# A change to a kernel

A Trainium2 kernel in Tile for eight cores. Each change is traced through the code before it is run; then its result is given, and at the end why.

## The inputs

From the reference program:

~~~python
kernel_name = 'mk_xattn_ffn_d1_seqx_r2_db2d44'
~~~

The reference program's inputs, by name, type and shape, before any split over the cores:

~~~text
x: bfloat16 [32, 512, 512]
ctx_1024: bfloat16 [32, 512, 512]
L0_xattn_Wq: bfloat16 [512, 512]
L0_xattn_bq: bfloat16 [512]
L0_xattn_Wk: bfloat16 [512, 512]
L0_xattn_bk: bfloat16 [512]
L0_xattn_Wv: bfloat16 [512, 512]
L0_xattn_bv: bfloat16 [512]
L0_ffn_gate_weight: bfloat16 [8, 512]
L0_ffn_ln_gamma: bfloat16 [512]
L0_ffn_ln_beta: bfloat16 [512]
L0_ffn_wi: bfloat16 [8, 512, 2048]
L0_ffn_wo: bfloat16 [8, 2048, 512]
L0_ffn_conf_w1: bfloat16 [256, 512]
L0_ffn_conf_b1: bfloat16 [256]
L0_ffn_conf_w2: bfloat16 [1, 256]
L0_ffn_conf_b2: bfloat16 [1]
L0_ffn_comp_w: bfloat16 [1, 512]
L0_ffn_comp_b: bfloat16 [1]
~~~

## The kernel

This version passes the check below. Parts that the changes do not touch are left out, as marked.

~~~python
import numpy as np
import ml_dtypes
import concourse.bass as bass
import concourse.tile as tile
from concourse import mybir
BF = mybir.dt.bfloat16
F32 = mybir.dt.float32
I32 = mybir.dt.int32
U32 = mybir.dt.uint32
U16 = mybir.dt.uint16
ALU = mybir.AluOpType
ACTF = mybir.ActivationFunctionType
AX = mybir.AxisListType
GROUPS = [list(range(8))]
S = 512
D = 512
NB = 4
RW = 516
EPS = 1e-5
OOB = 65535.0
def input_shard_spec():
    sh = ("core_a", "core_b", "hbm")
    return {
        "x": (sh, None, None),
        "ctx_1024": (sh, None, None),
        "L0_ffn_wi": (sh, None, None),
        "L0_ffn_wo": (sh, None, None),
    }
def _consts():
    lam = np.arange(S) / S
    alpha = float(np.clip(1.0 * (1.0 + 0.5 * (1.5 - 2.0) / 2.0), 0.1, 3.0))
    beta = 2 * 1 + 1 - 2 * 1.5
    wave = np.sin(alpha * lam) * np.cos(-2.0 * lam + beta * lam**2)
    sg = lambda z: 1.0 / (1.0 + np.exp(-z))
    b = lambda z: 0.9 * 0.5 + 0.1 * sg(z)
    ms = 0.4 * b(0.7) + 0.3 * b(0.8) + 0.3 * b(0.6)
    k = np.arange(S)
    kf = (k.astype(np.float32) + np.float32(1e-10)).astype(np.float64)
    G = np.exp(1j * 1.5 * np.arctan(np.log(kf))) ** 3
    Gs = (G + np.conj(G[(-k) % S])) / 2
    p = np.arange(128)
    tok = np.zeros((4, 128), np.int64)
# ... lines 43 to 63 stand in the diff
    spec[1] = spec[3] = sgn.reshape(-1)
    wavef = (1 + 0.1 * wave)[tok].T
    return dict(F=Fm, Inv=Inv, spec=spec, wavef=wavef, ms=ms,
                gdc=float(Gs[0].real) / S, gny=float(Gs[256].real) / S, tok=tok)
def _bf(a):
    return np.ascontiguousarray(np.asarray(a, np.float64).astype(np.float32).astype(ml_dtypes.bfloat16))
def _f32(a):
    return np.ascontiguousarray(np.asarray(a, np.float32))
def kernel(tc: tile.TileContext, ins: dict, outs: list) -> None:
    nc = tc.nc
    C = _consts()
    ins = {k: v[tuple(slice(None) for _ in v.shape)] for k, v in ins.items()}
    out = outs[0][:, :, :].rearrange("b s d -> (b s) d")
    F_d = nc.inline_tensor(_bf(C["F"]), "cF")
    Inv_d = nc.inline_tensor(_bf(C["Inv"]), "cInv")
    spec_d = nc.inline_tensor(_bf(C["spec"]), "cSpec")
    wav_d = nc.inline_tensor(_f32(C["wavef"]), "cWav")
    id_d = nc.inline_tensor(_bf(np.eye(128)), "cId")
    tri = np.zeros((128, 256))
    tri[:, :128] = np.triu(np.ones((128, 128)), 1)
    tri[:, 128:] = 1.0
    tri_d = nc.inline_tensor(_bf(tri), "cTri")
    io = np.zeros((128, 64 + 128))
    io[:, :64] = np.arange(64)
    io[:, 64:] = np.arange(128)
    io_d = nc.inline_tensor(_bf(io), "cIota")
    vals = np.zeros((8, 128, 3, 16))
    rmask = np.zeros((8, 1, 8))
    for r in range(8):
        for i in range(4):
            for j in range(4):
                n = C["tok"][j]
# ... lines 96 to 98 left out
        rmask[r, 0, :r] = 1.0
    vals_d = nc.inline_tensor(_bf(vals), "cVals")
    rmask_d = nc.inline_tensor(_f32(rmask), "cRmask")
    e8 = np.tile(np.concatenate([np.arange(8) * 8.0, 8.0 - np.arange(8)]), (128, 1))
    e8_d = nc.inline_tensor(_f32(e8), "cE8")
    allg = nc.dram_tensor("allg", [NB * 8 * 512, RW], U16)
    from contextlib import ExitStack
    with ExitStack() as st:
        cp = st.enter_context(tc.sbuf_pool(name="cp", bufs=1))
# ... lines 108 to 261 stand in the diff
            G.tensor_tensor(spv[:, :, :, 0], spv[:, :, :, 0], biasf[:], ALU.add)
            def ham(o, a, bb):
                t = wk.tile([128, 4, 4, 2], F32, name="hamt")
                G.tensor_tensor(t[:], a.unsqueeze(2).broadcast_to([128, 4, 4, 2]), bb.unsqueeze(1).broadcast_to([128, 4, 4, 2]), ALU.mult)
                terms = [
                    [(0, 0, 1), (1, 1, -1), (2, 2, -1), (3, 3, -1)],
                    [(0, 1, 1), (1, 0, 1), (2, 3, 1), (3, 2, -1)],
                    [(0, 2, 1), (1, 3, -1), (2, 0, 1), (3, 1, 1)],
                    [(0, 3, 1), (1, 2, 1), (2, 1, -1), (3, 0, 1)],
                ]
                for c4, ts in enumerate(terms):
                    cur = t[:, ts[0][0], ts[0][1], :]
                    for (i, j, sg_) in ts[1:]:
                        G.tensor_tensor(o[:, c4, :], cur, t[:, i, j, :], ALU.add if sg_ > 0 else ALU.subtract)
                        cur = o[:, c4, :]
            hq = wk.tile([128, 4, 2], F32, name="hq")
            ham(hq, spv[:, 0], spv[:, 1])
            hp = wk.tile([128, 4, 2], F32, name="hp")
            ham(hp, hq[:], spv[:, 2])
            G.tensor_scalar(hp[:, :, 0], hp[:, :, 0], C["gdc"], None, ALU.mult)
            G.tensor_scalar(hp[:, :, 1], hp[:, :, 1], C["gny"], None, ALU.mult)
# ... lines 283 to 380 stand in the diff
                    allg[b * 4096:(b + 1) * 4096, :].rearrange("(r h p l) w -> r p h (l w)", r=8, h=2, l=2),
                    rowu[:].rearrange("p (h l) w -> p h (l w)", h=2),
# ... lines 383 to 399 stand in the diff
            V.tensor_tensor(lg[:], zs[:, :, 0:8], zs[:, :, 8:16], ALU.add)
            V.tensor_tensor(lg[:], lg[:], bc(ab[:, 0, :]), ALU.mult)
            t2 = wk.tile([128, 4, 8], F32, name="t2")
            V.tensor_tensor(t2[:], bc(ab[:, 1, :]), bc1(ST[:, 0:8]), ALU.mult)
            V.tensor_tensor(lg[:], lg[:], t2[:], ALU.add)
            V.tensor_tensor(lg[:], lg[:], bc1(ST[:, 8:16]), ALU.add)
            mx = small("mx")
            V.reduce_max(mx[:], lg[:], AX.X)
# ... lines 408 to 420 stand in the diff
        SPf = one.tile([128, 9, 8], BF, name="SPf")
# ... lines 422 to 428 stand in the diff
        cnt = one.tile([1, 8], F32, name="cnt")
        V.tensor_copy(cnt[:], rp[0:1, 64:72])
        cntall = one.tile([1, 8, 8], F32, name="cntall")
        with tc.collective(replica_groups=GROUPS, shared_outs=[cntall[:]], sems=1, stream="small") as cc:
            inc = cc.remote_dma_broadcast_einops(cntall[:], cnt[:], remote_sem=cc.sems[0], repeat="R p f -> S p R f")
            cc.wait_inc(cc.sems[0], inc, acquire=[cntall[:]])
        cm = one.tile([1, 8, 8], F32, name="cm")
# ... lines 436 to 445 stand in the diff
        V.tensor_tensor(rk[:, :, 0, :], rpv, offb, ALU.add)
        V.tensor_tensor(rk[:, :, 1, :], rk[:, :, 0, :], ohv[:, :, 0, :], ALU.add)
        ohf = OH[:].rearrange("p b j e -> p (b j) e")
        rk2 = one.tile([128, 16, 8], F32, name="rk2")
        V.tensor_tensor(rk2[:], rk[:].rearrange("p g l e -> p (g l) e"), ohf, ALU.mult)
        rks = one.tile([128, 16], F32, name="rks")
        V.reduce_sum(rks[:], rk2[:], AX.X)
        V.tensor_tensor(rk2[:], ohf, e8c[:, 0:8].unsqueeze(1).broadcast_to([128, 16, 8]), ALU.mult)
        er = one.tile([128, 16], F32, name="er")
        V.reduce_sum(er[:], rk2[:], AX.X)
        nk = one.tile([128, 16], F32, name="nk")
        V.tensor_scalar(nk[:], rks[:], 1023.5, 200.0, ALU.is_ge, ALU.mult)
        V.tensor_tensor(er[:], er[:], nk[:], ALU.add)
        rki = one.tile([128, 16], I32, name="rki")
        V.tensor_copy(rki[:], rks[:])
        hii = one.tile([128, 16], I32, name="hii")
        V.tensor_scalar(hii[:], rki[:], 7, None, ALU.logical_shift_right)
        loi = one.tile([128, 16], I32, name="loi")
        V.tensor_scalar(loi[:], rki[:], 127, None, ALU.bitwise_and)
        hif = one.tile([128, 16], F32, name="hif")
        V.tensor_copy(hif[:], hii[:])
        hib = one.tile([128, 16], BF, name="hib")
# ... lines 468 to 484 stand in the diff
            V.tensor_copy(tb[:, v, :], tps[:])
        tball = one.tile([8, 8, 512], BF, name="tball")
# ... lines 487 to 498 stand in the diff
        for w in range(2):
            V.scalar_tensor_tensor(gi[:, w, :], iv[:, w, :], 128.0, iv[:, 2, :], ALU.mult, ALU.add)
        V.tensor_scalar(gi[:], gi[:], -1.0, 0.0, ALU.add, ALU.max)
        V.tensor_tensor(gi[:, 1, :], gi[:, 1, :], emp[:], ALU.add)
        gidx = one.tile([128, 8], I32, name="gidx")
        V.tensor_copy(gidx[:], gi[:, 0, :])
        sidx = one.tile([128, 8], I32, name="sidx")
# ... lines 506 to 511 stand in the diff
        for blk in range(NBLK):
            rows = []
            tokT = wk.tile([128, 4, NT], BF, name="tokT")
            for t in range(TPB):
                gt = blk * TPB + t
                rw = wk.tile([128, RW], U16, name="rw", bufs=8)
                G.indirect_dma_start(out=rw[:], out_offset=None, in_=allg[:, :], in_offset=bass.IndirectOffsetOnAxis(ap=gidx[:, gt:gt + 1].bitcast(U32), axis=0))
                rows.append(rw)
# ... lines 520 to 526 stand in the diff
                    V.tensor_scalar(tokT[:, c, t * 128:(t + 1) * 128], ps[:, c * 128:(c + 1) * 128], gb[:, 0, c:c + 1], gb[:, 1, c:c + 1], ALU.mult, ALU.add)
            hT = wk.tile([128, 16, NT], BF, name="hT", bufs=1)
            for ic in range(16):
                ps = pm.tile([128, 512], F32, name="mm")
                for c in range(4):
                    T.matmul(ps[:, 0:NT], wi_s[:, c, ic * 128:(ic + 1) * 128], tokT[:, c, :], start=(c == 0), stop=(c == 3))
                A.activation(hT[:, ic, :], ps[:, 0:NT], ACTF.Gelu)
            for hf in range(TPB // 2):
                fin = wk.tile([128, 2, 514], U16, name="fin")
                for t2 in range(2):
                    t = hf * 2 + t2
                    gt = blk * TPB + t
                    ps = pm.tile([128, 512], F32, name="mm")
                    for ic in range(16):
                        T.matmul(ps[:], hT[:, ic, t * 128:(t + 1) * 128], wo_s[:, ic, :], start=(ic == 0), stop=(ic == 15))
                    V.scalar_tensor_tensor(fin[:, t2, 0:512].bitcast(BF), ps[:], iv[:, 3, gt:gt + 1], rows[t][:, 0:512].bitcast(BF), ALU.mult, ALU.add)
                    V.tensor_copy(fin[:, t2, 512:514].bitcast(I32), sidx[:, gt:gt + 1])
                frx = wk.tile([128, 8, 2, 514], U16, name="frx")
                with tc.collective(replica_groups=GROUPS, shared_outs=[frx[:]], sems=1, stream="big") as cc:
                    inc = cc.remote_dma_broadcast_einops(frx[:].rearrange("p r t w -> p r (t w)"), fin[:].rearrange("p t w -> p (t w)"), remote_sem=cc.sems[0], repeat="R p f -> S p R f")
                    cc.wait_inc(cc.sems[0], inc, acquire=[frx[:]])
                for t2 in range(2):
                    for e in range(8):
                        si = G.indirect_dma_start(out=out, out_offset=bass.IndirectOffsetOnAxis(ap=frx[:, e, t2, 512:514].bitcast(U32), axis=0), in_=frx[:, e, t2, 0:512].bitcast(BF), in_offset=None, bounds_check=16383, oob_is_err=False)
                        tc.declare_no_dep(si.ins, group="scat", reason="every token row is written by one scatter")
                        tc.add_to_no_dep_group("scat", si.ins)
~~~

## The check

Each version is built for the chip and then run in the instruction-level simulator with its race detector on. The run must end, and the outputs must be finite and agree with the reference within bounds. A version can fail by a data race, a semaphore race, a deadlock, NaN or inf, wrong values, a read of memory that it has not written, or a refusal by the build. The simulator fills memory that was never written with NaN and refuses most reads of bytes that still belong to an earlier tile. Tile gives a tile its slot at its first write; tiles of one tag take their slots in the order in which the code first writes them, while other ready work may be reordered; a deadlock over slots is found when the kernel is built. The race detector takes semaphore waits and drains, with what follows from them, as order. Queue order serves between TensorE's matmuls and transposes, except in the row-tile case below; on another engine it does not order a compute instruction's write after an earlier compute instruction's read, whatever the distance. It also counts as data races, when nothing orders them, two engines on one PSUM bank and 32-partition quadrant, reads included; two matmuls from different row tiles of one tiling mode into one bank and quadrant; and two Pool instructions in which different Q7 cores both read or both write the same 16 partitions, the cores being counted from each operand's start partition. A wait on an engine's compute instruction covers its earlier compute instructions. Most reads of SBUF or PSUM bytes last written under another tensor's name are refused, padding included.

## Change 1, to the kernel above

~~~diff
--- before.py
+++ after.py
@@ -43,21 +43,26 @@
     for h in range(2):
         for l in range(2):
             tok[h * 2 + l] = h * 256 + p * 2 + l
-    kk = np.arange(256)
-    Fm = np.zeros((128, 4, 512))
+    Fm = np.zeros((128, 2, 2, 256))
+    for l in range(2):
+        n = p * 2 + l
+        for par in range(2):
+            ang = 2 * np.pi * np.outer(n, 2 * np.arange(128) + par) / S
+            Fm[:, l, par, :128] = np.cos(ang)
+            im = -np.sin(ang)
+            if par == 0:
+                im[:, 0] = np.where(n % 2 == 0, 1.0, -1.0)
+            Fm[:, l, par, 128:] = im
     Inv = np.zeros((128, 4, 512))
-    for j in range(4):
-        ang = 2 * np.pi * np.outer(tok[j], kk) / S
-        Fm[:, j, :256] = np.cos(ang)
-        im = -np.sin(ang)
-        im[:, 0] = np.where(tok[j] % 2 == 0, 1.0, -1.0)
-        Fm[:, j, 256:] = im
-        E = np.exp(2j * np.pi * np.outer(kk, tok[j]) / S) * (2.0 / S * Gs[:256])[:, None]
-        E[0] = 0
-        E = E * (ms * ms * 0.5)
-        for fc in range(2):
-            Inv[:, fc, j * 128:(j + 1) * 128] = E[fc * 128:(fc + 1) * 128].real
-            Inv[:, 2 + fc, j * 128:(j + 1) * 128] = -E[fc * 128:(fc + 1) * 128].imag
+    for fc in range(2):
+        fr = 2 * np.arange(128) + fc
+        for j in range(4):
+            E = np.exp(2j * np.pi * np.outer(fr, tok[j]) / S) * (2.0 / S * Gs[fr])[:, None]
+            if fc == 0:
+                E[0] = 0
+            E = E * (ms * ms * 0.5)
+            Inv[:, fc, j * 128:(j + 1) * 128] = E.real
+            Inv[:, 2 + fc, j * 128:(j + 1) * 128] = -E.imag
     sgn = np.where(tok % 2 == 0, 1.0, -1.0)
     spec = np.zeros((4, 512))
     spec[0] = spec[2] = 1.0
@@ -108,154 +113,177 @@
         one = st.enter_context(tc.sbuf_pool(name="one", bufs=1))
         wst = ExitStack()
         wk = wst.enter_context(tc.sbuf_pool(name="wk", bufs=2))
-        pm = st.enter_context(tc.psum_pool(name="pm", bufs=4))
-        pt = st.enter_context(tc.psum_pool(name="pt", bufs=2))
-        psm = st.enter_context(tc.psum_pool(name="psm", bufs=1))
+        pm = st.enter_context(tc.psum_pool(name="pm", bufs=3))
+        px = st.enter_context(tc.psum_pool(name="px", bufs=5))
+        def pxt(shape):
+            t = px.tile([128, 512], F32, name="x1")
+            n = int(np.prod(shape[1:]))
+            return t[0:shape[0], 0:n]
         V, A, T, G, SY = nc.vector, nc.scalar, nc.tensor, nc.gpsimd, nc.sync
         pid = nc.sync.partition_id()
         def load(name, shape, dt, src):
             t = cp.tile(shape, dt, name=name)
             SY.dma_start(out=t[:], in_=src)
             return t
+        xt_all, mt_all = [], [None] * NB
+        for b in range(NB):
+            xt_all.append(cp.tile([128, 4, 512], BF, name="xt%d" % b))
+        def load_mt(eng, b):
+            mt_all[b] = wk.tile([128, 4, 512], BF, name="mt", bufs=2)
+            ld(eng, mt_all[b], "ctx_1024", b)
+        def ld(eng, t, name, b):
+            eng.dma_start(out=t[:].rearrange("p (h l) d -> p h (l d)", h=2), in_=ins[name][b].rearrange("(h p l) d -> p h (l d)", h=2, l=2))
+        load_mt(SY, 0)
+        ld(A, xt_all[0], "x", 0)
+        Fc = load("Fc", [128, 2, 2, 256], BF, F_d[:, :, :, :])
         ident = load("ident", [128, 128], BF, id_d[:, :])
-        Fc = load("Fc", [128, 4, 512], BF, F_d[:, :, :])
-        Wr = []
-        for n in ("q", "k", "v"):
-            t = one.tile([128, 4, 512], BF, name="Wr" + n)
+        Wr = [None] * 3
+        for i, n in ((1, "k"), (2, "v"), (0, "q")):
+            t = wk.tile([128, 4, 512], BF, name="E", bufs=3)
             A.dma_start(out=t[:], in_=ins["L0_xattn_W" + n].rearrange("(c p) i -> p c i", p=128))
-            Wr.append(t)
-        Invc = load("Invc", [128, 4, 512], BF, Inv_d[:, :, :])
-        specc = load("specc", [4, 512], BF, spec_d[:, :])
+            Wr[i] = t
         wav = load("wav", [128, 4], F32, wav_d[:, :])
-        tric = load("tric", [128, 256], BF, tri_d[:, :])
-        ioc = load("ioc", [128, 192], BF, io_d[:, :])
-        e8c = load("e8c", [128, 16], F32, e8_d[:, :])
-        valc = load("valc", [128, 3, 16], BF, vals_d[bass.ds(pid, 1), :, :, :].rearrange("o p v c -> (o p) v c"))
-        rmc = load("rmc", [1, 8], F32, rmask_d[bass.ds(pid, 1), :, :].rearrange("o p c -> (o p) c"))
         biasr = cp.tile([128, 3, 4], BF, name="biasr")
         for i, n in enumerate(("q", "k", "v")):
             SY.dma_start(out=biasr[:, i, :], in_=ins["L0_xattn_b" + n].rearrange("(c p) -> p c", p=128), allow_slow_non_contiguous=True)
+        for b in range(1, NB):
+            ld(SY, xt_all[b], "x", b)
+            if b == 1:
+                load_mt(A, 1)
+                Invc = load("Invc", [128, 4, 512], BF, Inv_d[:, :, :])
+                specc = load("specc", [4, 512], BF, spec_d[:, :])
+        tric = load("tric", [128, 256], BF, tri_d[:, :])
+        gater = cp.tile([8, 512], BF, name="gater")
+        SY.dma_start(out=gater[:], in_=ins["L0_ffn_gate_weight"][:, :])
         gbr = cp.tile([128, 2, 4], BF, name="gbr")
         SY.dma_start(out=gbr[:, 0, :], in_=ins["L0_ffn_ln_gamma"].rearrange("(c p) -> p c", p=128), allow_slow_non_contiguous=True)
         SY.dma_start(out=gbr[:, 1, :], in_=ins["L0_ffn_ln_beta"].rearrange("(c p) -> p c", p=128), allow_slow_non_contiguous=True)
-        gater = cp.tile([8, 512], BF, name="gater")
-        SY.dma_start(out=gater[:], in_=ins["L0_ffn_gate_weight"][:, :])
+        e8c = load("e8c", [128, 16], F32, e8_d[:, :])
+        ioc = load("ioc", [128, 192], BF, io_d[:, :])
+        valc = load("valc", [128, 3, 16], BF, vals_d[bass.ds(pid, 1), :, :, :].rearrange("o p v c -> (o p) v c"))
+        rmc = load("rmc", [1, 8], F32, rmask_d[bass.ds(pid, 1), :, :].rearrange("o p c -> (o p) c"))
         biasf = cp.tile([128, 3, 4], F32, name="biasf")
         V.tensor_scalar(biasf[:], biasr[:], 512.0, None, ALU.mult)
         gb = cp.tile([128, 2, 4], F32, name="gb")
         V.tensor_copy(gb[:], gbr[:])
-        mhalf = cp.tile([128, 4], F32, name="mhalf")
+        mhalf = cp.tile([128, 16], F32, name="mhalf")
         V.memset(mhalf[:], -0.5)
-        phalf = cp.tile([128, 4], F32, name="phalf")
-        V.memset(phalf[:], 0.5)
-        ebase = cp.tile([128, 4], F32, name="ebase")
+        ebase = cp.tile([128, 16], F32, name="ebase")
         V.memset(ebase[:], float(np.e))
         ones1 = cp.tile([1, 128], F32, name="ones1")
         V.memset(ones1[:], 1.0)
-        WT = []
-        for i in range(3):
+        def wtrans(i):
             wt = cp.tile([128, 4, 512], BF, name="WT%d" % i)
+            wn = cp.tile([128, 4, 512], BF, name="WN%d" % i)
             for ic in range(4):
-                ps = pt.tile([128, 512], BF, name="tp")
+                ps = pm.tile([128, 512], F32, name="mm")
+                pb = ps[:, 0:256].bitcast(BF)
                 for oc in range(4):
-                    T.transpose(ps[:, oc * 128:(oc + 1) * 128], Wr[i][:, oc, ic * 128:(ic + 1) * 128], ident[:])
-                A.copy(wt[:, ic, :], ps[:])
-            WT.append(wt)
-        gG = cp.tile([128, 4, 16], BF, name="gG")
-        ST = cp.tile([128, 16], F32, name="ST")
-        ps = pt.tile([128, 512], BF, name="tp")
-        for c in range(4):
-            T.transpose(ps[:, c * 128:c * 128 + 8], gater[:, c * 128:(c + 1) * 128], ident[0:8, 0:8])
-        gT = cp.tile([128, 4, 8], F32, name="gT")
-        V.tensor_copy(gT[:], ps[:].rearrange("p (c k) -> p c k", c=4)[:, :, 0:8])
-        gf = cp.tile([128, 2, 4, 8], F32, name="gf")
-        for w in range(2):
-            V.tensor_tensor(gf[:, w], gT[:], gb[:, w, :].unsqueeze(2).broadcast_to([128, 4, 8]), ALU.mult)
-        ghl = cp.tile([128, 2, 2, 4, 8], BF, name="ghl")
-        V.tensor_copy(ghl[:, 0], gf[:])
-        V.tensor_tensor(ghl[:, 1], gf[:], ghl[:, 0], ALU.subtract)
-        V.tensor_copy(gG[:, :, 0:8], ghl[:, 0, 0])
-        V.tensor_copy(gG[:, :, 8:16], ghl[:, 1, 0])
-        pss = psm.tile([128, 16], F32, name="sm")
-        for w in range(2):
-            n = 0
-            for hl in range(2):
-                for c in range(4):
-                    T.matmul(pss[:, w * 8:(w + 1) * 8], tric[:, 128:256], ghl[:, hl, w, c, :], start=(n == 0), stop=(n == 7))
-                    n += 1
-        V.tensor_copy(ST[:], pss[:])
+                    T.transpose(pb[:, oc * 128:(oc + 1) * 128], Wr[i][:, oc, ic * 128:(ic + 1) * 128], ident[:])
+                A.copy(wt[:, ic, :], pb)
+                G.tensor_copy(wn[:, ic, :], wt[:, ic, :])
+                G.tensor_scalar(wn[:, ic, 256:384], wt[:, ic, 256:384], -1.0, None, ALU.mult)
+            return wt, wn
         wi_s = cp.tile([128, 4, 2048], BF, name="wi_s")
-        wo_s = cp.tile([128, 16, 512], BF, name="wo_s")
         OH = cp.tile([128, 4, 4, 8], BF, name="OH")
-        RKI = cp.tile([128, 4, 4], F32, name="RKI")
         WG = cp.tile([128, 4, 4], F32, name="WG")
-        def stats(src_list, tag):
-            bs = wk.tile([128, 4, 6], F32, name="bs" + tag)
-            mv = wk.tile([128, 4, 2], F32, name="mv" + tag)
+        MV = cp.tile([128, 16, 2], F32, name="MV")
+        SGm = cp.tile([128, 16], F32, name="SGm")
+        NBm = cp.tile([128, 16], F32, name="NBm")
+        qts = [None] * NB
+        def xstats(b):
+            bs = wk.tile([128, 4, 6], F32, name="bsx")
             for j in range(4):
-                V.bn_stats(bs[:, j, :], src_list[j])
+                V.bn_stats(bs[:, j, :], xt_all[b][:, j, :])
             for j in range(4):
-                V.bn_aggr(mv[:, j, :], bs[:, j, :])
-            r = wk.tile([128, 4], F32, name="r" + tag)
-            G.tensor_scalar(r[:], mv[:, :, 1], EPS, None, ALU.add)
-            G.tensor_tensor(r[:], r[:], mhalf[:], ALU.pow)
-            return mv, r
-        def small(name):
-            return wk.tile([128, 4], F32, name=name)
-        for b in range(NB):
-            xt = wk.tile([128, 4, 512], BF, name="xt")
-            mt = wk.tile([128, 4, 512], BF, name="mt")
-            SY.dma_start(out=xt[:].rearrange("p (h l) d -> p h (l d)", h=2), in_=ins["x"][b].rearrange("(h p l) d -> p h (l d)", h=2, l=2))
-            A.dma_start(out=mt[:].rearrange("p (h l) d -> p h (l d)", h=2), in_=ins["ctx_1024"][b].rearrange("(h p l) d -> p h (l d)", h=2, l=2))
-            if b == 1:
-                SY.dma_start(out=wi_s[:], in_=ins["L0_ffn_wi"].rearrange("o (c p) i -> (o p) c i", p=128))
-                A.dma_start(out=wo_s[:], in_=ins["L0_ffn_wo"].rearrange("o (c p) i -> (o p) c i", p=128))
-            mv, r = stats([xt[:, j, :] for j in range(4)], "x")
-            n2 = small("n2")
-            G.tensor_tensor(n2[:], r[:], r[:], ALU.mult)
-            G.tensor_tensor(n2[:], n2[:], mv[:, :, 1], ALU.mult)
-            G.tensor_scalar(n2[:], n2[:], 512.0, None, ALU.mult)
-            G.tensor_tensor(n2[:], n2[:], phalf[:], ALU.pow)
-            G.tensor_scalar(n2[:], n2[:], -1.0, None, ALU.mult)
-            sg = small("sg")
-            G.tensor_tensor(sg[:], ebase[:], n2[:], ALU.pow)
-            G.tensor_scalar(sg[:], sg[:], 1.0, None, ALU.add)
-            V.reciprocal(sg[:], sg[:])
-            om = small("om")
+                V.bn_aggr(MV[:, b * 4 + j, :], bs[:, j, :])
+        def xchain(eng, b0, b1):
+            n = (b1 - b0) * 4
+            sl = slice(b0 * 4, b1 * 4)
+            mean, var = MV[:, sl, 0], MV[:, sl, 1]
+            def t(name):
+                return one.tile([128, n], F32, name="%s_%d" % (name, b0))
+            r, n2, om = t("xr"), t("xn"), t("xo")
+            G.tensor_scalar(r[:], var, EPS, None, ALU.add)
+            G.tensor_tensor(r[:], r[:], mhalf[:, 0:n], ALU.pow)
+            eng.tensor_tensor(n2[:], r[:], r[:], ALU.mult)
+            eng.tensor_tensor(n2[:], n2[:], var, ALU.mult)
+            eng.tensor_scalar(n2[:], n2[:], 512.0, None, ALU.mult)
+            eng.tensor_scalar(om[:], n2[:], 1e-30, None, ALU.add)
+            G.tensor_tensor(om[:], om[:], mhalf[:, 0:n], ALU.pow)
+            eng.tensor_tensor(n2[:], om[:], n2[:], ALU.mult)
+            eng.tensor_scalar(n2[:], n2[:], -1.0, None, ALU.mult)
+            G.tensor_tensor(om[:], ebase[:, 0:n], n2[:], ALU.pow)
+            eng.tensor_scalar(om[:], om[:], 1.0, None, ALU.add)
+            V.reciprocal(om[:], om[:])
+            sg = SGm[:, sl]
+            eng.tensor_scalar(sg, om[:], -3.9, None, ALU.mult)
             for _ in range(10):
-                G.tensor_scalar(om[:], sg[:], -1.0, 1.0, ALU.mult, ALU.add)
-                G.tensor_scalar(sg[:], sg[:], 3.9, None, ALU.mult)
-                G.tensor_tensor(sg[:], sg[:], om[:], ALU.mult)
-            G.tensor_scalar(sg[:], sg[:], 0.1, 0.95, ALU.mult, ALU.add)
-            G.tensor_tensor(sg[:], sg[:], wav[:], ALU.mult)
-            G.tensor_tensor(sg[:], sg[:], r[:], ALU.mult)
-            nb = small("nb")
-            G.tensor_tensor(nb[:], sg[:], mv[:, :, 0], ALU.mult)
-            G.tensor_scalar(nb[:], nb[:], -1.0, None, ALU.mult)
-            qt = wk.tile([128, 4, 512], BF, name="qt", bufs=1)
+                if eng is V:
+                    V.scalar_tensor_tensor(sg, sg, 3.9, sg, ALU.add, ALU.mult)
+                else:
+                    G.tensor_scalar(om[:], sg, 3.9, None, ALU.add)
+                    G.tensor_tensor(sg, sg, om[:], ALU.mult)
+            eng.tensor_scalar(sg, sg, -0.1 / 3.9, 0.95, ALU.mult, ALU.add)
+            wv_ = wav[:].unsqueeze(1).broadcast_to([128, b1 - b0, 4])
+            sg3 = sg.rearrange("p (b j) -> p b j", j=4)
+            eng.tensor_tensor(sg3, sg3, wv_, ALU.mult)
+            eng.tensor_tensor(sg, sg, r[:], ALU.mult)
+            eng.tensor_tensor(NBm[:, sl], sg, mean, ALU.mult)
+            eng.tensor_scalar(NBm[:, sl], NBm[:, sl], -1.0, None, ALU.mult)
+        def qapply(eng, b):
+            qt = wk.tile([128, 4, 512], BF, name="qt", bufs=2)
             for j in range(4):
-                V.tensor_scalar(qt[:, j, :], xt[:, j, :], sg[:, j:j + 1], nb[:, j:j + 1], ALU.mult, ALU.add)
-            AT = []
-            lo = wk.tile([128, 2, 4, 4], BF, name="lo")
-            for s, src in enumerate((mt, qt)):
-                at = wk.tile([128, 4, 512], BF, name="at%d" % s)
-                for c in range(4):
+                n = b * 4 + j
+                eng.tensor_scalar(qt[:, j, :], xt_all[b][:, j, :], SGm[:, n:n + 1], NBm[:, n:n + 1], ALU.mult, ALU.add)
+            qts[b] = qt
+        def fold(src):
+            f = wk.tile([128, 2, 512], BF, name="fold", bufs=1)
+            V.tensor_tensor(f[:], src[:, 0:2, :], src[:, 2:4, :], ALU.subtract)
+            V.tensor_tensor(src[:, 0:2, :], src[:, 0:2, :], src[:, 2:4, :], ALU.add)
+            V.tensor_copy(src[:, 2:4, :], f[:])
+        def dft(src, s, lo):
+            at = wk.tile([128, 4, 512], BF, name="at%d" % s)
+            for c in range(4):
+                ps = pm.tile([128, 512], F32, name="mm")
+                pv = ps[:].rearrange("p (r f k) -> p r f k", r=2, f=2)
+                for par in range(2):
+                    for l in range(2):
+                        T.matmul(pv[:, :, par, :], src[:, par * 2 + l, c * 128:(c + 1) * 128], Fc[:, l, par, :], start=(l == 0), stop=(l == 1))
+                A.copy(at[:, c, :], ps[:])
+                V.tensor_copy(lo[:, s, c, 0:2], at[:, c, 0:512:256])
+                V.tensor_tensor(lo[:, s, c, 2:4], ps[:, 0:512:256], at[:, c, 0:512:256], ALU.subtract)
+            return at
+        def proj(o, src):
+            E = wk.tile([128, 4, 2, 2, 128], BF, name="E", bufs=3)
+            for ri in range(2):
+                for fc in range(2):
                     ps = pm.tile([128, 512], F32, name="mm")
-                    for j in range(4):
-                        T.matmul(ps[:], src[:, j, c * 128:(c + 1) * 128], Fc[:, j, :], start=(j == 0), stop=(j == 3))
-                    A.copy(at[:, c, :], ps[:])
-                    V.tensor_copy(lo[:, s, c, 0:2], at[:, c, 0:512:256])
-                    V.tensor_tensor(lo[:, s, c, 2:4], ps[:, 0:512:256], at[:, c, 0:512:256], ALU.subtract)
-                AT.append(at)
-            ATm, ATq = AT
-            sp = psm.tile([128, 48], F32, name="sm")
+                    f0 = ri * 256 + fc * 128
+                    for c in range(4):
+                        T.matmul(ps[:], src[:, c, f0:f0 + 128], WT[o][ri][:, c, :], start=(c == 0), stop=(c == 3))
+                    A.copy(E[:, :, ri, fc, :], ps[:].rearrange("p (c k) -> p c k", c=4))
+            e = E[:].rearrange("p c r f k -> p c r (f k)")
+            m = wk.tile([128, 8, 256], BF, name="M%d" % o)
+            er0, er1 = e[:, 0:4:2, 0, :], e[:, 1:4:2, 0, :]
+            ei0, ei1 = e[:, 0:4:2, 1, :], e[:, 1:4:2, 1, :]
+            V.tensor_tensor(m[:, 0:4:3, :], er0, ei1, ALU.subtract)
+            V.tensor_tensor(m[:, 1:5:3, :], ei0, er1, ALU.add)
+            V.tensor_tensor(m[:, 6, :], e[:, 0, 0, :], e[:, 1, 1, :], ALU.add)
+            V.tensor_tensor(m[:, 5, :], e[:, 2, 0, :], e[:, 3, 1, :], ALU.add)
+            V.tensor_tensor(m[:, 7, :], e[:, 0, 1, :], e[:, 1, 0, :], ALU.subtract)
+            V.tensor_tensor(m[:, 2, :], e[:, 2, 1, :], e[:, 3, 0, :], ALU.subtract)
+            return m
+        def spec_path(lo):
+            spt = px.tile([128, 512], F32, name="x1")
+            sp = spt[:, 0:48]
             for o in range(3):
                 s = 1 if o == 0 else 0
                 for c4 in range(4):
                     for c in range(4):
-                        T.matmul(sp[:, (o * 4 + c4) * 4:(o * 4 + c4 + 1) * 4], WT[o][:, c, c4 * 128:(c4 + 1) * 128], lo[:, s, c, :], start=(c == 0), stop=(c == 3))
+                        T.matmul(sp[:, (o * 4 + c4) * 4:(o * 4 + c4 + 1) * 4], WT[o][0][:, c, c4 * 128:(c4 + 1) * 128], lo[:, s, c, :], start=(c == 0), stop=(c == 3))
             spx = wk.tile([128, 3, 4, 4], F32, name="spx")
-            V.tensor_copy(spx[:], sp[:].rearrange("p (o c k) -> p o c k", o=3, c=4))
+            A.copy(spx[:], sp.rearrange("p (o c k) -> p o c k", o=3, c=4))
             spv = wk.tile([128, 3, 4, 2], F32, name="spv")
             G.tensor_tensor(spv[:], spx[:, :, :, 0:2], spx[:, :, :, 2:4], ALU.add)
             G.tensor_scalar(spv[:, 1:3], spv[:, 1:3], C["ms"], None, ALU.mult)
@@ -283,98 +311,88 @@
             hl = wk.tile([128, 4, 4], BF, name="hl")
             G.tensor_copy(hl[:, :, 0:2], hp[:])
             G.tensor_tensor(hl[:, :, 2:4], hp[:], hl[:, :, 0:2], ALU.subtract)
-            spr_ps = psm.tile([4, 512], F32, name="sm2")
+            return hl
+        def front(b):
+            lo = wk.tile([128, 2, 4, 4], BF, name="lo")
+            atm = dft(mt_all[b], 0, lo)
+            mk = proj(1, atm)
+            mv_ = proj(2, atm)
+            atq = dft(qts[b], 1, lo)
+            mq = proj(0, atq)
+            return mq, mk, mv_, lo
+        def matprod(a, bm):
+            t = wk.tile([128, 2, 2, 2, 1024], BF, name="T", bufs=1)
+            av = a[:].rearrange("p (i l r) k -> p i l r k", i=2, l=2)
+            bv = bm[:].rearrange("p (l q) k -> p l q k", l=2)
+            for p in range(2):
+                for l in range(2):
+                    V.tensor_tensor(t[:, p, l].rearrange("p i (q k) -> p i q k", q=4),
+                                    av[:, :, l, p, :].unsqueeze(2).broadcast_to([128, 2, 4, 256]),
+                                    bv[:, l].unsqueeze(1).broadcast_to([128, 2, 4, 256]), ALU.mult)
+            tf = t[:].rearrange("p r l i k -> p r l (i k)")
+            u = tf[:, :, 0]
+            for p in range(2):
+                V.tensor_tensor(u[:, p], tf[:, p, 0], tf[:, p, 1], ALU.add)
+            c = wk.tile([128, 8, 256], BF, name="C", bufs=1)
+            uv = u.rearrange("p r (e s k) -> p r e s k", e=4, s=2)
+            V.tensor_tensor(c[:, 0:8:2, :], uv[:, 0, :, 0], uv[:, 1, :, 1], ALU.subtract)
+            V.tensor_tensor(c[:, 1:8:2, :], uv[:, 0, :, 1], uv[:, 1, :, 0], ALU.add)
+            return c
+        def products(mq, mk, mv_):
+            c1 = matprod(mq, mk)
+            c2 = matprod(c1, mv_)
+            cv = c2[:].rearrange("p (e r) (f k) -> p e r f k", e=4, f=2)
+            P = wk.tile([128, 2, 2, 4, 128], BF, name="P", bufs=1)
+            V.tensor_tensor(P[:, :, :, 0, :], cv[:, 0], cv[:, 3], ALU.add)
+            V.tensor_tensor(P[:, :, :, 3, :], cv[:, 2], cv[:, 1], ALU.subtract)
+            V.tensor_tensor(P[:, 0, :, 1, :], cv[:, 0, 1], cv[:, 3, 1], ALU.subtract)
+            V.tensor_tensor(P[:, 1, :, 1, :], cv[:, 3, 0], cv[:, 0, 0], ALU.subtract)
+            V.tensor_tensor(P[:, 0, :, 2, :], cv[:, 1, 1], cv[:, 2, 1], ALU.add)
+            V.scalar_tensor_tensor(P[:, 1, :, 2, :], cv[:, 1, 0], -1.0, cv[:, 2, 0], ALU.mult, ALU.subtract)
+            return P
+        def small(name):
+            return wk.tile([128, 4], F32, name=name)
+        def back(b, P, hl):
+            spt = px.tile([128, 512], F32, name="x1")
             for c4 in range(4):
-                T.matmul(spr_ps[:, c4 * 128:(c4 + 1) * 128], hl[:, c4, :], ident[:], start=True, stop=True)
+                T.matmul(spt[0:4, c4 * 128:(c4 + 1) * 128], hl[:, c4, :], ident[:], start=True, stop=True)
             spr = wk.tile([4, 512], BF, name="spr")
-            V.tensor_copy(spr[:], spr_ps[:])
-            M = []
-            for o in range(3):
-                src = ATq if o == 0 else ATm
-                E = wk.tile([128, 4, 2, 2, 128], BF, name="E", bufs=3)
-                for ri in range(2):
-                    for fc in range(2):
-                        ps = pm.tile([128, 512], F32, name="mm")
-                        f0 = ri * 256 + fc * 128
-                        for c in range(4):
-                            T.matmul(ps[:], src[:, c, f0:f0 + 128], WT[o][:, c, :], start=(c == 0), stop=(c == 3))
-                        A.copy(E[:, :, ri, fc, :], ps[:].rearrange("p (c k) -> p c k", c=4))
-                e = E[:].rearrange("p (a s) r f k -> p a s r (f k)", s=2)
-                nr = 2 if o == 0 else 3
-                m = wk.tile([128, 4, nr, 256], BF, name="M%d" % o, bufs=1)
-                rr, ii = (0, 1) if o == 0 else (1, 2)
-                V.tensor_tensor(m[:, 0:2, rr, :], e[:, :, 0, 0, :], e[:, :, 1, 1, :], ALU.subtract)
-                V.tensor_tensor(m[:, 0:2, ii, :], e[:, :, 0, 1, :], e[:, :, 1, 0, :], ALU.add)
-                V.tensor_tensor(m[:, 2:4, rr, :], e[:, :, 0, 0, :], e[:, :, 1, 1, :], ALU.add)
-                V.tensor_tensor(m[:, 2:4, ii, :], e[:, :, 0, 1, :], e[:, :, 1, 0, :], ALU.subtract)
-                if o:
-                    V.tensor_scalar(m[:, :, 0, :], m[:, :, 2, :], -1.0, None, ALU.mult)
-                M.append(m)
-            def matprod(a, bm, cout):
-                U = []
-                for l in range(2):
-                    ts = []
-                    for p in range(2):
-                        t = wk.tile([128, 2, 2, 2, 256], BF, name="T%d" % p)
-                        bj = bm[:, 2 * l:2 * l + 2, 1 - p:3 - p, :]
-                        for i in range(2):
-                            e_ = (0, 3)[i] if l == 0 else (1, 2)[i]
-                            V.tensor_tensor(
-                                t[:, i],
-                                a[:, e_, p, :].unsqueeze(1).unsqueeze(1).broadcast_to([128, 2, 2, 256]),
-                                bj, ALU.mult)
-                        ts.append(t)
-                    u = wk.tile([128, 2, 2, 2, 256], BF, name="U%d" % l, bufs=1)
-                    V.tensor_tensor(u[:], ts[0][:], ts[1][:], ALU.add)
-                    U.append(u)
-                u1, u2 = U
-                V.tensor_tensor(cout[0], u1[:, 0, 0], u2[:, 0, 1], ALU.subtract)
-                V.tensor_tensor(cout[1], u1[:, 0, 1], u2[:, 0, 0], ALU.add)
-                V.tensor_tensor(cout[2], u2[:, 1, 0], u1[:, 1, 1], ALU.subtract)
-                V.tensor_tensor(cout[3], u1[:, 1, 0], u2[:, 1, 1], ALU.add)
-            c1 = wk.tile([128, 4, 2, 256], BF, name="c1", bufs=1)
-            matprod(M[0], M[1], [c1[:, i] for i in range(4)])
-            c2 = wk.tile([128, 4, 2, 256], BF, name="c2", bufs=1)
-            matprod(c1, M[2], [c2[:, i] for i in range(4)])
-            P = wk.tile([128, 2, 2, 4, 128], BF, name="P", bufs=1)
-            cv = c2[:].rearrange("p e r (f k) -> p e r f k", f=2)
-            for ri in range(2):
-                V.tensor_tensor(P[:, ri, :, 0:4:2, :].rearrange("p f a k -> p a f k"), cv[:, 0:2, ri], cv[:, 2:4, ri], ALU.add)
-            V.tensor_tensor(P[:, 0, :, 1:4:2, :].rearrange("p f a k -> p a f k"), cv[:, 0:2, 1], cv[:, 2:4, 1], ALU.subtract)
-            V.tensor_tensor(P[:, 1, :, 1:4:2, :].rearrange("p f a k -> p a f k"), cv[:, 2:4, 0], cv[:, 0:2, 0], ALU.subtract)
+            A.copy(spr[:], spt[0:4, :])
             xps = []
+            bs = wk.tile([128, 4, 6], F32, name="bsy")
+            mv1 = wk.tile([128, 4, 2], F32, name="mvy")
             for j in range(4):
-                ps = pm.tile([128, 512], F32, name="mm")
-                T.matmul(ps[:], ident[:], xt[:, j, :], start=True, stop=False)
-                T.matmul(ps[:], specc[:, j * 128:(j + 1) * 128], spr[:], start=False, stop=False)
+                ps = px.tile([128, 512], F32, name="x1")
+                T.matmul(ps[:], ident[:], xt_all[b][:, j, :], start=True, stop=False)
                 for kc in range(4):
-                    T.matmul(ps[:], Invc[:, kc, j * 128:(j + 1) * 128], P[:, kc // 2, kc % 2].rearrange("p c k -> p (c k)"), start=False, stop=(kc == 3))
+                    T.matmul(ps[:], Invc[:, kc, j * 128:(j + 1) * 128], P[:, kc // 2, kc % 2].rearrange("p c k -> p (c k)"), start=False, stop=False)
+                T.matmul(ps[:], specc[:, j * 128:(j + 1) * 128], spr[:], start=False, stop=True)
+                V.bn_stats(bs[:, j, :], ps[:])
+                V.bn_aggr(mv1[:, j, :], bs[:, j, :])
                 xps.append(ps)
-            mv1, r1 = stats([p_[:] for p_ in xps], "y")
+            r1 = small("r1")
+            V.tensor_scalar(r1[:], mv1[:, :, 1], EPS, None, ALU.add)
+            G.tensor_tensor(r1[:], r1[:], mhalf[:, 0:4], ALU.pow)
+            onep = small("onep")
+            V.tensor_scalar(onep[:], r1[:], 1.0, None, ALU.add)
+            nmr = small("nmr")
+            V.scalar_tensor_tensor(nmr[:], mv1[:, :, 0], -1.0, r1[:], ALU.mult, ALU.mult)
+            rowu = wk.tile([128, 4, RW], U16, name="row")
+            row = rowu[:].bitcast(BF)
+            for j in range(4):
+                A.activation(row[:, j, 0:512], xps[j][:], ACTF.Identity, bias=nmr[:, j:j + 1], scale=onep[:, j:j + 1])
             r2 = small("r2")
-            G.tensor_tensor(r2[:], r1[:], r1[:], ALU.mult)
-            G.tensor_tensor(r2[:], r2[:], mv1[:, :, 1], ALU.mult)
-            G.tensor_scalar(r2[:], r2[:], EPS, None, ALU.add)
-            G.tensor_tensor(r2[:], r2[:], mhalf[:], ALU.pow)
-            G.tensor_tensor(r2[:], r2[:], r1[:], ALU.mult)
-            onep = small("onep")
-            G.tensor_scalar(onep[:], r1[:], 1.0, None, ALU.add)
-            nmr = small("nmr")
-            G.tensor_tensor(nmr[:], mv1[:, :, 0], r1[:], ALU.mult)
-            G.tensor_scalar(nmr[:], nmr[:], -1.0, None, ALU.mult)
+            V.tensor_tensor(r2[:], r1[:], r1[:], ALU.mult)
+            V.tensor_tensor(r2[:], r2[:], mv1[:, :, 1], ALU.mult)
+            V.tensor_scalar(r2[:], r2[:], EPS, None, ALU.add)
+            G.tensor_tensor(r2[:], r2[:], mhalf[:, 0:4], ALU.pow)
+            V.tensor_tensor(r2[:], r2[:], r1[:], ALU.mult)
             inv1 = small("inv1")
             V.reciprocal(inv1[:], onep[:])
-            rowu = wk.tile([128, 4, RW], U16, name="row", bufs=2)
-            row = rowu[:].bitcast(BF)
             ab = wk.tile([128, 2, 4], F32, name="ab")
-            G.tensor_tensor(ab[:, 0, :], r2[:], inv1[:], ALU.mult)
-            G.tensor_tensor(ab[:, 1, :], ab[:, 0, :], mv1[:, :, 0], ALU.mult)
-            G.tensor_scalar(ab[:, 1, :], ab[:, 1, :], -1.0, None, ALU.mult)
-            rowf = rowu[:, :, 512:516].bitcast(F32)
-            G.tensor_copy(rowf.rearrange("p j k -> p k j"), ab[:])
-            for j in range(4):
-                A.activation(row[:, j, 0:512], xps[j][:], ACTF.Identity, bias=nmr[:, j:j + 1], scale=onep[:, j:j + 1])
-            ag = allg[b * 4096:(b + 1) * 4096, :].rearrange("(r h p l) w -> r h p (l w)", r=8, h=2, l=2)
+            V.tensor_tensor(ab[:, 0, :], r2[:], inv1[:], ALU.mult)
+            V.scalar_tensor_tensor(ab[:, 1, :], ab[:, 0, :], -1.0, mv1[:, :, 0], ALU.mult, ALU.mult)
+            V.tensor_copy(rowu[:, :, 512:516].bitcast(F32).rearrange("p j k -> p k j"), ab[:])
             agc = allg[b * 4096:(b + 1) * 4096, :].rearrange("(r n) w -> r n w", r=8)
             with tc.collective(replica_groups=GROUPS, shared_outs=[agc], sems=1, stream="big") as cc:
                 inc = cc.remote_dma_broadcast_einops(
@@ -383,17 +401,19 @@
                     remote_sem=cc.sems[0], repeat="R p h f -> S R p h f")
                 cc.wait_inc(cc.sems[0], inc, acquire=[agc])
             SY.dma_start(out=out.rearrange("(r i n) d -> i r n d", r=8, i=4)[b], in_=agc[:, :, 0:512].bitcast(BF), cond=(pid == 0))
-            zp = psm.tile([128, 64], F32, name="sm")
+            return row, ab
+        def gating(b, row, ab):
+            zp = px.tile([128, 512], F32, name="x1")
             for j in range(4):
-                ps = pt.tile([128, 512], BF, name="tp")
+                ps = px.tile([128, 512], F32, name="x1")[:, 0:256].bitcast(BF)
                 for c in range(4):
                     T.transpose(ps[:, c * 128:(c + 1) * 128], row[:, j, c * 128:(c + 1) * 128], ident[:])
                 bT = wk.tile([128, 512], BF, name="bT")
-                V.tensor_copy(bT[:], ps[:])
+                A.copy(bT[:], ps)
                 for c in range(4):
                     T.matmul(zp[:, j * 16:(j + 1) * 16], bT[:, c * 128:(c + 1) * 128], gG[:, c, :], start=(c == 0), stop=(c == 3))
             zs = wk.tile([128, 4, 16], F32, name="zs")
-            V.tensor_copy(zs[:], zp[:].rearrange("p (j k) -> p j k", j=4))
+            V.tensor_copy(zs[:], zp[:, 0:64].rearrange("p (j k) -> p j k", j=4))
             lg = wk.tile([128, 4, 8], F32, name="lg")
             bc = lambda ap: ap.unsqueeze(2).broadcast_to([128, 4, 8])
             bc1 = lambda ap: ap.unsqueeze(1).broadcast_to([128, 4, 8])
@@ -408,13 +428,76 @@
             V.tensor_tensor(lg[:], lg[:], bc(mx[:]), ALU.subtract)
             ex = wk.tile([128, 4, 8], F32, name="ex")
             A.activation(ex[:], lg[:], ACTF.Exp)
-            sm = small("smx")
-            V.reduce_sum(sm[:], ex[:], AX.X)
-            V.reciprocal(WG[:, b, :], sm[:])
             V.tensor_scalar(t2[:], lg[:], 0.0, None, ALU.is_equal)
             V.tensor_tensor(t2[:], t2[:], bc1(e8c[:, 8:16]), ALU.mult)
             V.reduce_max(mx[:], t2[:], AX.X)
             V.tensor_tensor(OH[:, b], t2[:], bc(mx[:]), ALU.is_equal)
+            sm = small("smx")
+            V.reduce_sum(sm[:], ex[:], AX.X)
+            V.reciprocal(WG[:, b, :], sm[:])
+        WT = [None] * 3
+        fold(mt_all[0])
+        WT[1] = wtrans(1)
+        xstats(0)
+        xchain(V, 0, 1)
+        WT[2] = wtrans(2)
+        qapply(V, 0)
+        fold(qts[0])
+        WT[0] = wtrans(0)
+        lo = wk.tile([128, 2, 4, 4], BF, name="lo")
+        atm = dft(mt_all[0], 0, lo)
+        mk = proj(1, atm)
+        mv_ = proj(2, atm)
+        for b in range(1, NB):
+            xstats(b)
+        xchain(G, 1, NB)
+        atq = dft(qts[0], 1, lo)
+        mq = proj(0, atq)
+        fr = (mq, mk, mv_, lo)
+        gG = cp.tile([128, 4, 16], BF, name="gG")
+        ST = cp.tile([128, 16], F32, name="ST")
+        ps = px.tile([128, 512], F32, name="x1")[:, 0:256].bitcast(BF)
+        for c in range(4):
+            T.transpose(ps[:, c * 128:c * 128 + 8], gater[:, c * 128:(c + 1) * 128], ident[0:8, 0:8])
+        gT = cp.tile([128, 4, 8], F32, name="gT")
+        V.tensor_copy(gT[:], ps.rearrange("p (c k) -> p c k", c=4)[:, :, 0:8])
+        gf = cp.tile([128, 2, 4, 8], F32, name="gf")
+        for w in range(2):
+            V.tensor_tensor(gf[:, w], gT[:], gb[:, w, :].unsqueeze(2).broadcast_to([128, 4, 8]), ALU.mult)
+        ghl = cp.tile([128, 2, 2, 4, 8], BF, name="ghl")
+        V.tensor_copy(ghl[:, 0], gf[:])
+        V.tensor_tensor(ghl[:, 1], gf[:], ghl[:, 0], ALU.subtract)
+        V.tensor_copy(gG[:, :, 0:8], ghl[:, 0, 0])
+        V.tensor_copy(gG[:, :, 8:16], ghl[:, 1, 0])
+        pss = pxt([128, 16])
+        for w in range(2):
+            n = 0
+            for hl in range(2):
+                for c in range(4):
+                    T.matmul(pss[:, w * 8:(w + 1) * 8], tric[:, 128:256], ghl[:, hl, w, c, :], start=(n == 0), stop=(n == 7))
+                    n += 1
+        V.tensor_copy(ST[:], pss)
+        SY.dma_start(out=wi_s[:], in_=ins["L0_ffn_wi"].rearrange("o (c p) i -> (o p) c i", p=128))
+        qapply(V, 1)
+        fold(qts[1])
+        fold(mt_all[1])
+        prev = None
+        for b in range(NB):
+            mq, mk, mv_, lo = fr
+            P = products(mq, mk, mv_)
+            hl = spec_path(lo)
+            if b + 1 < NB:
+                fr = front(b + 1)
+            if prev is not None:
+                gating(*prev)
+            if b + 2 < NB:
+                load_mt(SY, b + 2)
+                qapply(V, b + 2)
+                fold(qts[b + 2])
+                fold(mt_all[b + 2])
+            row, ab = back(b, P, hl)
+            prev = (b, row, ab)
+        gating(*prev)
         SG = one.tile([128, 8, 8], BF, name="SG")
         ohv = OH[:].rearrange("p b (h l) e -> p (b h) l e", h=2)
         V.tensor_tensor(SG[:], ohv[:, :, 0, :], ohv[:, :, 1, :], ALU.add)
@@ -422,7 +505,7 @@
         V.memset(SPf[:, 0, :], 0.0)
         for g in range(8):
             V.tensor_tensor(SPf[:, g + 1, :], SPf[:, g, :], SG[:, g, :], ALU.add)
-        rp = psm.tile([128, 72], F32, name="sm")
+        rp = pxt([128, 72])
         T.matmul(rp[:, 0:64], tric[:, 0:128], SG[:].rearrange("p g e -> p (g e)"), start=True, stop=False)
         T.matmul(rp[:, 0:64], tric[:, 128:256], SPf[:, 0:8, :].rearrange("p g e -> p (g e)"), start=False, stop=True)
         T.matmul(rp[:, 64:72], tric[:, 128:256], SPf[:, 8, :], start=True, stop=True)
@@ -436,10 +519,10 @@
         V.tensor_tensor(cm[:], cntall[:], rmc[:].unsqueeze(2).broadcast_to([1, 8, 8]), ALU.mult)
         off1 = one.tile([1, 8], F32, name="off1")
         V.reduce_sum(off1[:], cm[:].rearrange("p r e -> p e r"), AX.X)
-        ofp = psm.tile([128, 8], F32, name="sm2")
-        T.matmul(ofp[:], ones1[:], off1[:], start=True, stop=True)
+        ofp = pxt([128, 8])
+        T.matmul(ofp, ones1[:], off1[:], start=True, stop=True)
         offs = one.tile([128, 8], F32, name="offs")
-        V.tensor_copy(offs[:], ofp[:])
+        V.tensor_copy(offs[:], ofp)
         rk = one.tile([128, 8, 2, 8], F32, name="rk")
         rpv = rp[:, 0:64].rearrange("p (g e) -> p g e", e=8)
         offb = offs[:].unsqueeze(1).broadcast_to([128, 8, 8])
@@ -468,17 +551,19 @@
         V.tensor_tensor(hib[:], hif[:], er[:], ALU.add)
         lob = one.tile([128, 16], BF, name="lob")
         V.tensor_copy(lob[:], loi[:])
-        hoh = one.tile([128, 16, 64], BF, name="hoh")
-        V.tensor_tensor(hoh[:], ioc[:, 0:64].unsqueeze(1).broadcast_to([128, 16, 64]), hib[:].unsqueeze(2).broadcast_to([128, 16, 64]), ALU.is_equal)
-        loh = one.tile([128, 16, 128], BF, name="loh")
-        V.tensor_tensor(loh[:], ioc[:, 64:192].unsqueeze(1).broadcast_to([128, 16, 128]), lob[:].unsqueeze(2).broadcast_to([128, 16, 128]), ALU.is_equal)
+        big = wk.tile([128, 2, 2, 2, 1024], BF, name="T", bufs=1)
+        bigf = big[:].rearrange("p a b c k -> p (a b c k)")
+        hoh = bigf[:, 0:1024].rearrange("p (c k) -> p c k", c=16)
+        loh = bigf[:, 1024:3072].rearrange("p (c k) -> p c k", c=16)
+        V.tensor_tensor(hoh, ioc[:, 0:64].unsqueeze(1).broadcast_to([128, 16, 64]), hib[:].unsqueeze(2).broadcast_to([128, 16, 64]), ALU.is_equal)
+        V.tensor_tensor(loh, ioc[:, 64:192].unsqueeze(1).broadcast_to([128, 16, 128]), lob[:].unsqueeze(2).broadcast_to([128, 16, 128]), ALU.is_equal)
         wv = one.tile([128, 4, 16], BF, name="wv")
         V.tensor_copy(wv[:, 0:3, :], valc[:])
         V.tensor_copy(wv[:, 3, :], WG[:].rearrange("p b j -> p (b j)"))
         tb = one.tile([64, 4, 128], BF, name="tb")
         for v in range(4):
-            hv = wk.tile([128, 16, 64], BF, name="hv")
-            V.tensor_tensor(hv[:], hoh[:], wv[:, v, :].unsqueeze(2).broadcast_to([128, 16, 64]), ALU.mult)
+            hv = bigf[:, 3072 + v * 1024:4096 + v * 1024].rearrange("p (c k) -> p c k", c=16)
+            V.tensor_tensor(hv, hoh, wv[:, v, :].unsqueeze(2).broadcast_to([128, 16, 64]), ALU.mult)
             tps = pm.tile([64, 128], F32, name="mm")
             for c in range(16):
                 T.matmul(tps[:], hv[:, c, :], loh[:, c, :], start=(c == 0), stop=(c == 15))
@@ -487,12 +572,12 @@
         with tc.collective(replica_groups=GROUPS, shared_outs=[tball[:]], sems=1, stream="small") as cc:
             inc = cc.remote_dma_broadcast_einops(tball[:], tb[:].rearrange("p v k -> p (v k)"), remote_sem=cc.sems[0], rearrange="R (S t) f -> S t R f")
             cc.wait_inc(cc.sems[0], inc, acquire=[tball[:]])
-        ip = psm.tile([128, 32], F32, name="sm2")
+        ip = pxt([128, 32])
         for v in range(4):
             for r in range(8):
                 T.matmul(ip[:, v * 8:(v + 1) * 8], tball[:, r, v * 128:(v + 1) * 128], ident[0:8, 0:8], start=(r == 0), stop=(r == 7))
         iv = one.tile([128, 4, 8], F32, name="iv")
-        V.tensor_copy(iv[:], ip[:].rearrange("p (v t) -> p v t", v=4))
+        V.tensor_copy(iv[:], ip.rearrange("p (v t) -> p v t", v=4))
         emp = one.tile([128, 8], F32, name="emp")
         V.tensor_scalar(emp[:], iv[:, 2, :], 0.5, OOB, ALU.is_lt, ALU.mult)
         gi = one.tile([128, 2, 8], F32, name="gi")
@@ -506,6 +591,8 @@
         V.tensor_copy(sidx[:], gi[:, 1, :])
         wst.close()
         wk = st.enter_context(tc.sbuf_pool(name="fk", bufs=2, reuse_waits="tile"))
+        wo_s = wk.tile([128, 16, 512], BF, name="wo_s", bufs=1)
+        A.dma_start(out=wo_s[:], in_=ins["L0_ffn_wo"].rearrange("o (c p) i -> (o p) c i", p=128))
         NBLK = 2
         TPB = 8 // NBLK
         NT = TPB * 128
@@ -520,7 +607,7 @@
                 tk = wk.tile([128, 512], BF, name="tk")
                 rf = rw[:, 512:516].bitcast(F32)
                 V.tensor_scalar(tk[:], rw[:, 0:512].bitcast(BF), rf[:, 0:1], rf[:, 1:2], ALU.mult, ALU.add)
-                ps = pt.tile([128, 512], BF, name="tp")
+                ps = px.tile([128, 512], F32, name="x1")[:, 0:256].bitcast(BF)
                 for c in range(4):
                     T.transpose(ps[:, c * 128:(c + 1) * 128], tk[:, c * 128:(c + 1) * 128], ident[:])
                 for c in range(4):
~~~

### Trace

**1. Hunks in order.**
- `_consts`: `Fm` becomes [128,2,2,256] and `Inv` rows are reordered by parity of frequency.
- Pools: `pt` and `psm` go; `pm` has 3 slots, `px` has 5 under tag `x1`.
- Loads: `xt` moves to `cp`; `mt` is prefetched; `Wr` uses tag `E`.
- Setup: `wtrans` also makes `WN`, with columns 256:384 negated.
- Front: `xchain`, `fold`, a split DFT, and new `proj`, `matprod` and `products`.
- Back: `specc` is the last matmul; `gating` runs one batch late.
- Tail: `hoh`, `loh` and `hv` are cut from a `T` tile; `wo_s` moves into pool `fk`.

**2. Does the folded DFT give the old spectrum?** Tile row j = h*2+l holds token h*256+2p+l. `fold` leaves x[n]+x[n+256] in rows 0:2 and the difference in 2:4. The factor for the upper half at frequency 2k+par is (-1)^par, so `src[:, par * 2 + l, ...]` with `n = p * 2 + l` is exact. Nyquist sits at par 0, k 0, imaginary. n and n+256 have equal parity, so the sum serves. `pv` is (r f k): DC is column 0 and Nyquist 256, which `0:512:256` reads. `Inv` uses `fr = 2 * np.arange(128) + fc` and zeroes `E[0]` only for fc 0. The spectrum agrees.

**3. Accumulation in the DFT bank.** For c=0: par 0 l 0 starts, l 1 adds; then par 1 l 0 starts and clears the bank's bits. Does that destroy par 0? The PSUM page of the Trainium skill states that such a start clears bits and not data. Par 0 has already finished, and the two groups use disjoint columns. All 512 columns are written before `A.copy`. The output is [128,2,128] against 256 moving columns: equal counts, inside the tile's 512 fp32 columns, one bank.

**4. The quaternion algebra.** Let M0=Z0+iZ1, M1=Z2+iZ3, M2=Z0-iZ1, M3=Z2-iZ3. With Im Z2 negated by `wn`:
- m0, m1 = Re M0, Im M0.
- m2 = -Im Z2-Re Z3 = -Im M1, m3 = Re M1: the pair is iM1.
- m4 = -Im Z2+Re Z3 = -Im M3, m5 = Re M3: the pair is iM3.
- m6, m7 = M2.

So m is the 2x2 matrix [[M0,iM1],[iM3,M2]]. All eight slots are written: 0:4:3 gives 0,3; 1:5:3 gives 1,4; then 6,5,7,2.

The old results were c0=a0b0-a1b3, c1=a0b1+a1b2, c2=a2b2-a3b1, c3=a3b0+a2b3. The matrix product gives c0, i·c1, i·c3, c2.

**5. `matprod` indices.** `t[p,l,i,(q k)]` is a[i,l,p]·b[l,q]; 4×256=1024 fills the last axis. `u` sums over l in place in `tf[p,0]`. `uv` splits 2048 as e=4, s=2, k=256. Even rows of c take re·re−im·im, odd rows re·im+im·re. The row order (e r) is the (i l r) that the second call expects.

In `products`, component 3 is cv2−cv1 = −i(c1−c3), as before. Component 2 has real part cv[1,1]+cv[2,1] = Re c1+Re c3, and imaginary part −Re cv1−Re cv2 = Im c1+Im c3. Components 0 and 1 match the deleted lines. `spec_path` takes `WT[o][0]`, the unnegated copy.

**6. `xchain`.** With y=−3.9x, the logistic step is y'=y(y+3.9), which both branches compute. The end factor −0.1/3.9 restores 0.1x. At x=1 the step gives exactly 0, as the old form did. The square root is n2·(n2+1e-30)^-0.5. `MV[:, sl]` for batches 1 to 3 follows their `xstats`; batch 0 is served by the first call. `SGm` and `NBm` columns are written before each `qapply`. The tiny tiles have names distinct by b0.

**7. Slots: can a tag lock up?** `E`: k, v, q weights take three slots; all three `wtrans` calls precede the first `proj`, so they are free. `mt`: batch 2 needs slot 0, last read by the batch 0 DFT traced before the loop; batch 3 is loaded after `front(2)` has replaced... the slot needed is batch 1's, last read in `front(1)`.

`qt` follows the same pattern. `lo`: `front(2)` reuses batch 0's slot, whose reader `spec_path` precedes it. `row` and `ab`: `back(2)` needs slot 0; `gating(0)` was issued in iteration 1. `T` with one buffer: the second product starts after c1 is complete. `C`: c2's first write follows the last multiply reading c1. No cycle appears.

**8. PSUM: 3+5 banks is 8.** In `back`, `spt` plus four `xps` are five live `x1` tiles, and `spt` is released by `A.copy(spr...)`, not by a later tile. In `gating`, `zp` stays live while the last three transpose tiles pass. `rp` stays live to `rk` beside `ofp`: two of five. V's `bn_stats` and A's `activation` touch one bank; these are tracked accesses of one tile, which Tile serializes by bank. Partial reads: `sp` 48 columns, `spt[0:4]`, `zp[:,0:64]`, and `gT`'s first eight per 128 are all written first under the same name. Each slice of `pb` is a 1 KiB prefix of its bank, fully written.

**9. Back order.** `ident` starts, Invc adds, `specc` with K=4 stops. Mixed K existed before; does moving it last open a race? The full-array matmuls and the 4-row one are not different row tiles of one tiling mode, and the wait on the last covers earlier ones. The sum is unchanged. `nmr`, `r2` and `ab` keep their formulas; both `rowu` parts are written before the broadcast.

**10. Engines and tail.** Pool touches only SBUF: `wn` from `wt`, never the PSUM tile. No VectorE instruction has two PSUM tensor inputs; `lo` subtraction has one. The overwrite of `wn` 256:384 is ordered by Tile and uses the same partitions. `bigf` has 8192 columns: hoh to 1024, loh to 3072, hv up to 7168, disjoint and written first. `wo_s` is loaded into `fk` after `wst.close()`; its readers are inside the block loop, and pool reuse waits cover the old tiles, none of which needs `wo_s`.

**11. Space.** `cp` is about 67 KiB (xt 16, WT and WN 24, wi_s 16, constants), `wk` about 110 (M 24, T 16, at 16, E 12), `one` about 13. The sum is near 190 of about 208 KiB, a margin well above 5 KiB. `fk` is about 87, smaller than `wk`.

**12. Precision.** `fold` adds one bf16 rounding to spectra already carried in bf16. It can shift routing near ties; the bound is not printed, so this is the residual doubt.

**13. Weighing.** No fault closed as certain. The riskiest new access is the strided two-group DFT output, closed by `start=(l == 0)` on disjoint columns with par 0 complete. The algebra and slot order hold, so a pass is forecast; rounding from `fold` is the main remaining risk, the builder's view of the strided output next.

Verdict before the run: it passes the check (chance of passing: 82 in 100).

### Result

The version passed the check.

## Why change 1 passed

A near version was refused by the build:

~~~text
ValueError: Not enough space for pool "pt" with 4 kb per partition, max_allocated=0 in MemoryType.PSUM. There was 1 banks left
Pool allocated at kernel.py:131
~~~

From that version to this one:

~~~diff
--- before.py
+++ after.py
@@ -115,6 +115,5 @@
         wk = wst.enter_context(tc.sbuf_pool(name="wk", bufs=2))
         pm = st.enter_context(tc.psum_pool(name="pm", bufs=3))
-        px = st.enter_context(tc.psum_pool(name="px", bufs=4))
-        pt = st.enter_context(tc.psum_pool(name="pt", bufs=2))
+        px = st.enter_context(tc.psum_pool(name="px", bufs=5))
         def pxt(shape):
             t = px.tile([128, 512], F32, name="x1")
@@ -407,9 +406,9 @@
             zp = px.tile([128, 512], F32, name="x1")
             for j in range(4):
-                ps = pt.tile([128, 512], BF, name="tp")
+                ps = px.tile([128, 512], F32, name="x1")[:, 0:256].bitcast(BF)
                 for c in range(4):
                     T.transpose(ps[:, c * 128:(c + 1) * 128], row[:, j, c * 128:(c + 1) * 128], ident[:])
                 bT = wk.tile([128, 512], BF, name="bT")
-                A.copy(bT[:], ps[:])
+                A.copy(bT[:], ps)
                 for c in range(4):
                     T.matmul(zp[:, j * 16:(j + 1) * 16], bT[:, c * 128:(c + 1) * 128], gG[:, c, :], start=(c == 0), stop=(c == 3))
@@ -458,9 +457,9 @@
         gG = cp.tile([128, 4, 16], BF, name="gG")
         ST = cp.tile([128, 16], F32, name="ST")
-        ps = pt.tile([128, 512], BF, name="tp")
+        ps = px.tile([128, 512], F32, name="x1")[:, 0:256].bitcast(BF)
         for c in range(4):
             T.transpose(ps[:, c * 128:c * 128 + 8], gater[:, c * 128:(c + 1) * 128], ident[0:8, 0:8])
         gT = cp.tile([128, 4, 8], F32, name="gT")
-        V.tensor_copy(gT[:], ps[:].rearrange("p (c k) -> p c k", c=4)[:, :, 0:8])
+        V.tensor_copy(gT[:], ps.rearrange("p (c k) -> p c k", c=4)[:, :, 0:8])
         gf = cp.tile([128, 2, 4, 8], F32, name="gf")
         for w in range(2):
@@ -609,5 +608,5 @@
                 rf = rw[:, 512:516].bitcast(F32)
                 V.tensor_scalar(tk[:], rw[:, 0:512].bitcast(BF), rf[:, 0:1], rf[:, 1:2], ALU.mult, ALU.add)
-                ps = pt.tile([128, 512], BF, name="tp")
+                ps = px.tile([128, 512], F32, name="x1")[:, 0:256].bitcast(BF)
                 for c in range(4):
                     T.transpose(ps[:, c * 128:(c + 1) * 128], tk[:, c * 128:(c + 1) * 128], ident[:])
~~~

The tightest budget here is PSUM: 8 banks of 2 KiB per partition by the PSUM page of the Trainium skill. The old kernel already used all of them: `pm` 4, `pt` 2, and `psm` one each for its tags `sm` and `sm2`. The near version asked for `pm` 3, `px` 4 and `pt` 2, nine in all. After the first two pools one bank was left, and the message refuses `pt` with "4 kb per partition" and "1 banks left".

The passing version drops `pt` and opens `px` with `bufs=5`: 3 + 5 = 8. Its transposes move to `px.tile([128, 512], F32, name="x1")[:, 0:256].bitcast(BF)`, a 1 KiB view inside one bank, in `gating`, in the gate-weight setup and in the FFN loop.

Sharing the tag must not lock it. In `back`, `spt` and four `xps` are five tiles for five slots, and `A.copy(spr[:], spt[0:4, :])` frees `spt` without needing a sixth. In `gating`, `zp` holds one slot while the later transpose tiles pass through the others, each freed by `A.copy(bT[:], ps)`.

The algebra holds too. The `start=(l == 0)` of parity 1 clears the bank's written-bits but no data, after parity 0 has finished, and its matmuls write other columns, so parity 0's data stays.

The trace in hindsight. Step 8 decided it: "3+5 banks is 8", with the five live `x1` tiles of `back` counted against five slots. That is the budget the near version broke at 3 + 4 + 2 = 9. The recounts hold: steps 4 and 5 give the old c0 to c3, with c1 and c3 carrying a factor i that `products` takes out, and the same four output components; `hv` ends at column 7168 of 8192; the pools sum to about 67 + 110 + 13 = 190 KiB. The result settles both doubts of step 13 for this check: the extra bf16 rounding in `fold` stayed within bounds, and the builder took the strided DFT output. Those values on a chip are not run.

To carry over. When PSUM pools are merged or resized, sum slots times banks over every pool open at the same time and each of its tags against 8, then count the tiles of the merged tag that are live at once and name the last access that frees each.
